# A change to a kernel

A Trainium2 kernel in raw Bass. Each change is traced through the code before it is run; then its result is given, and at the end why.

## The inputs

From the reference program:

~~~python
kernel_name = 'mk_sandwich_d1_jaxref_r4_f94bd4'
~~~

The reference program's inputs, by name, type and shape:

~~~text
L0_attn_hidden_states: float32 [4, 1024, 256]
L0_attn_Wq: float32 [256, 256]
L0_attn_Wk: float32 [256, 256]
L0_attn_Wv: float32 [256, 256]
L0_attn_Wb: float32 [4, 256]
L0_attn_conv_q: float32 [256, 4]
L0_attn_conv_k: float32 [256, 4]
L0_attn_conv_v: float32 [256, 4]
L0_attn_fir_s: float32 [4, 64, 3]
L0_attn_fir_m: float32 [4, 64, 15]
L0_attn_fir_l: float32 [4, 64, 63]
L0_attn_gate_w: float32 [4, 5, 256]
L0_attn_gate_b: float32 [4, 5]
L0_attn_log_temp: float32 [4, 1]
L0_attn_eps_param: float32 [4, 1]
L0_attn_norm_w: float32 [64]
L0_attn_Wo: float32 [256, 256]
L0_ffn_W_r: float32 [256, 256]
L0_ffn_W_k: float32 [256, 256]
L0_ffn_W_v: float32 [256, 256]
L0_ffn_mu_r: float32 [256]
L0_ffn_mu_k: float32 [256]
~~~

## The kernel

This version passes the check below. Parts that the changes do not touch are left out, as marked.

~~~python
from contextlib import ExitStack
import concourse.bass as bass
from concourse import mybir
F32 = mybir.dt.float32
ALU = mybir.AluOpType
ACT = mybir.ActivationFunctionType
AX = mybir.AxisListType.X
P = 128
B, L, D, H = 4, 1024, 256, 4
DK = D // H
C = 64
N = L // C
HALVES = D // P
PAIRS = H // 2
U = PAIRS * B
G4 = B
G5 = G4 + 1
BLK = B * N
TAPS = 4
PAD = TAPS - 1
LP = L + PAD
NG = 6
MS0 = 48
# ... lines 24 to 30 stand in the diff
C_R, C_ID, C_LOW, C_UP, C_NM1, C_HS, C_LV = 0, 64, 192, 256, 320, 384, 386
NCONST = C_LV + C * NL
NSMALL = 3 * HALVES * TAPS + 2 * HALVES + 1 + PAIRS * 5 + 2 * PAIRS
def build(nc, x, out, wgate, consts, smalls, wq, wk, wv, wo, wr, wfk, wfv, fl, fms):
    ctx = ExitStack()
    with ctx:
        def sb(name, shape):
            return ctx.enter_context(nc.sbuf_tensor(name, shape, F32))
        def sem(name):
            return ctx.enter_context(nc.semaphore(name))
        xnT_dram = nc.dram_tensor("xnT_scratch", (P, HALVES, B, LP), F32, kind="Internal").ap()
        v_dram = nc.dram_tensor("v_scratch", (N, P, U, DK), F32, kind="Internal").ap()
        cst = sb("cst", [P, NCONST])
        ident = cst[:, C_ID:C_ID + P]
        rstack = cst[:, C_R:C_R + C]
        low = cst[:, C_LOW:C_LOW + C]
# ... lines 47 to 49 left out
        twice = cst[:, C_R:C_R + P]
        def level_mask(l):
            return cst[:, C_LV + C * l:C_LV + C * (l + 1)]
        w = {k: sb("w_" + k, [P, HALVES, D]) for k in ("q", "k", "v", "o", "r", "fk", "fv")}
        w_gate = sb("w_gate", [P, HALVES, H * NG])
        small = sb("small", [P, NSMALL])
        conv_w = small[:, 0:24].rearrange("p (i h k) -> p i h k", i=3, h=HALVES)
        mu = small[:, 24:28].rearrange("p (i h) -> p i h", i=2)
        norm_w = small[:, 28:29]
        gb = small[:, 29:39].rearrange("p (r g) -> p r g", r=PAIRS)
        inv_temp = small[:, 39:41]
        mix_eps = small[:, 41:43]
        neg_half = sb("neg_half", [P, U])
        powers = sb("powers", [P, 2, U])
        mix_scale = sb("mix_scale", [P, PAIRS])
        gates = sb("gates", [P, NG, PAIRS, BLK])
# ... lines 66 to 76 stand in the diff
                n *= k
            view = whole[:, at[0]:at[0] + n]
            at[0] += n
            if len(shape) == 2:
                return view.rearrange("p (a b) -> p a b", b=shape[1])
            if len(shape) == 3:
                return view.rearrange("p (a b c) -> p a b c", b=shape[1], c=shape[2])
            return view
        M_TILES = L // P
        SA = 2 * M_TILES * D + HALVES * LP + HALVES * (C + L) + N * PAIRS * DK
        seq = sb("seq", [P, SA])
        sa = [0]
        xa = carve(seq, sa, M_TILES, D)
        xna = carve(seq, sa, M_TILES, D)
        xnT = carve(seq, sa, HALVES, LP)
        vT = carve(seq, sa, HALVES, C + L)
        vb = carve(seq, sa, N, PAIRS, DK)
# ... lines 94 to 100 stand in the diff
        rs_a = sb("rs_a", [P, M_TILES])
        cva = sb("cva", [P, 2, 256])
        ac = [0]
        def take(*shape):
            return carve(arena, ac, *shape)
        xwin, v_c, cv, kq, sq = take(HALVES, B, C + PAD), take(U, DK), take(4, B, C), take(U, 2, C), take(2 * U, C)
        Mt, Mc, X2, rest = (take(U, C) for _ in range(4))
        Z, Pm = (take(2 * G5, C) for _ in range(2))
        vp, S, ut, ov, o1, o2, osq, oT = (take(U, DK) for _ in range(8))
        x_in, t1, x1, xn2, th, f2, t3, y_out = (take(2, D) for _ in range(8))
        xf = take(HALVES, B, C + 1)
        dx, xr, xk, rl, ka = (take(HALVES, B * C) for _ in range(5))
        ssel, rk = take(2, U), take(2, U)
        rr, d2, qs, oms, ro = (take(1, U) for _ in range(5))
        ss64 = take(4 * U)[0:C]
        bn, mv, ve, rs = take(3, 2, 6), take(3, 2, 2), take(3, 2), take(3, 2)
        assert ac[0] <= A_V + A_T and sc[0] <= SA
        bank = [ctx.enter_context(nc.psum_tensor(f"bank{i}", [P, 512], F32)) for i in range(8)]
        s = {n: sem(n) for n in (
            "consts_in", "weights_in", "half_set", "pads_set",
            "xa_in", "a_stats", "a_rs", "a_normed", "a_xT", "a_xT_out", "a_xT_stored", "a_proj",
# ... lines 122 to 128 stand in the diff
            "umm", "ut", "state", "omm", "S", "o1", "o2", "osq", "oms", "ro", "obd", "oT_mm", "oT",
            "ymm", "st1", "r1", "t1", "x1", "st2", "r2", "xn2", "xT", "halo", "xf", "dx", "mix",
            "rmm", "kmm", "th", "rl", "ka", "vmm", "f2", "st3", "r3", "t3", "y_out", "stored")}
        block = ctx.enter_context(nc.Block())
        x4 = x.rearrange("b (n t) c -> b n t c", t=C)
        out4 = out.rearrange("b (n t) c -> b n t c", t=C)
        UPPER = [slice(0, 32), slice(64, 96)]
        HH = [slice(0, 64), slice(64, 128)]
        N_W = 7 + 1 + 1
        def alone(eng):
            eng.nop(nofuse=True)
        def grp(g):
            return slice(G4 * g, G4 * g + G4)
        def padded(g):
            return slice(G5 * g, G5 * g + G4)
        def units(ap, k=C):
            return ap.rearrange("p (u k) -> p u k", k=k)
        @block.sync
        def _(sp):
            xam = [x[b].rearrange("(m p) c -> p m c", p=P) for b in range(B)]
            sp.dma_start(xa, xam[0]).then_inc(s["xa_in"], 16)
            sp.dma_start(cst[:, :], consts).then_inc(s["consts_in"], 16)
            for key, src in (("v", wv), ("q", wq), ("k", wk), ("o", wo), ("r", wr), ("fk", wfk), ("fv", wfv)):
# ... lines 152 to 169 stand in the diff
                sp.dma_start(xnT_dram[:, :, b, :], xnT).then_inc(s["a_xT_stored"], 16)
            def v_store(b):
                sp.wait_ge(s["a_vb"], b * 16 + 16)
                alone(sp)
                for pr in range(PAIRS):
                    sp.dma_start(v_dst[:, pr, b], vb[:, :, pr, :]).then_inc(s["a_vb_stored"], 16)
            def sequence(b):
                xT_store(b)
                sp.wait_ge(s["a_normed"], b * 8 + 8)
                alone(sp)
                sp.dma_start(xa, x_flat[:, b + 1]).then_inc(s["xa_in"], 16)
                v_store(b)
            sequence(0)
            with sp.Fori(1, B - 1) as b:
# ... lines 184 to 194 stand in the diff
                for hf in range(HALVES):
                    sp.dma_start(xwin[:, hf], xnT_dram[:, hf, :, bass.ds(n * C, C + PAD)]).then_inc(s["window_in"], 16)
            def values_in(n):
                sp.wait_ge(s["vp"], n * 1)
                alone(sp)
                sp.wait_ge(s["ov"], n * 2)
                alone(sp)
                sp.dma_start(v_c, v_dram[n]).then_inc(s["v_in"], 16)
            def rows_in(n):
                sp.wait_ge(s["x1"], n * 1)
                alone(sp)
                for bb in range(2):
                    for j in range(2):
                        sp.dma_start(x_in[HH[bb], j, :], x4[2 * j + bb, n]).then_inc(s["x_in"], 16)
            def rows_out(n):
                sp.wait_ge(s["y_out"], n * 1 + 1)
                alone(sp)
# ... lines 212 to 218 stand in the diff
            values_in(0)
            rows_in(0)
            window_in(1)
            values_in(1)
            def chunk_step(n):
                window_in(n + 2)
                values_in(n + 2)
                rows_in(n + 1)
                rows_out(n)
            chunk_step(0)
            with sp.Fori(1, N - 2) as n:
                chunk_step(n)
            rows_in(N - 1)
            rows_out(N - 2)
            rows_out(N - 1)
            sp.wait_ge(s["stored"], 64 * N)
        @block.gpsimd
        def _(pool):
            pool.memset(neg_half[:, :], -0.5).then_inc(s["half_set"], 1)
            pool.memset(powers[:, 0], 0.5).then_inc(s["half_set"], 1)
            pool.memset(powers[:, 1], -0.5).then_inc(s["half_set"], 1)
            pool.memset(xnT[:, :, 0:PAD], 0.0).then_inc(s["pads_set"], 1)
            pool.memset(vT[:, :, 0:C], 0.0).then_inc(s["pads_set"], 1)
            pool.memset(arena[:, A_V:A_V + A_T], 0.0).then_inc(s["toep_zero"], 1)
            half8 = neg_half[:, 0:U].rearrange("p (a u) -> p a u", a=1)
            pool.wait_ge(s["half_set"], 3)
            def sequence(b):
                pool.wait_ge(s["a_stats"], b * 3 + 3)
                pool.tensor_tensor(rs_a[:, :], ve_a[:, :], neg_half[:, 0:M_TILES], ALU.pow).then_inc(s["a_rs"], 1)
            sequence(0)
            with pool.Fori(1, B) as b:
                sequence(b)
            pool.wait_ge(s["a_win"], 8 * B)
            pool.wait_ge(s["a_gate"], B)
# ... lines 253 to 270 stand in the diff
            pool.memset(xf, 0.0).then_inc(s["state_zero"], 1)
            pool.memset(Z, 0.0).then_inc(s["pad_zero"], 1)
            pool.memset(Pm, 0.0).then_inc(s["pad_zero"], 1)
            pool.wait_ge(s["state_zero"], 1)
            def row_gate(g, n):
                return gates[:, g, :, :].rearrange("p r (b n) -> p (r b) n", n=N)[:, :, bass.ds(n, 1)]
            def norms(n):
                pool.wait_ge(s["ssel"], n * 2 + 2)
                pool.wait_ge(s["norms"], n * 2)
                pool.wait_ge(s["vp"], n * 1)
                pool.tensor_tensor(rk, ssel, powers[:, :, :], ALU.pow).then_inc(s["norms"], 1)
                pool.wait_ge(s["norms"], n * 2 + 1)
                pool.wait_ge(s["o1"], n * 1)
                pool.tensor_tensor(qs.rearrange("p a (u o) -> p (a u) o", o=1), row_gate(3, n),
                                   rk[:, 1].rearrange("p (u o) -> p u o", o=1), ALU.mult).then_inc(s["norms"], 1)
            def values(n):
# ... lines 287 to 289 left out
                pool.tensor_tensor(vp, v_c, rk[:, 0].rearrange("p (u o) -> p u o", o=1).broadcast_to((P, U, DK)),
                                   ALU.mult).then_inc(s["vp"], 1)
            def direct(n):
                pool.wait_ge(s["v_in"], n * 16 + 16)
                local = fir[:, :, :, :].rearrange("p d r (b n) -> p (r b) d n", n=N)[:, :, :, bass.ds(n, 1)]
                pool.wait_ge(s["o2"], n * 1)
                pool.tensor_tensor(ov, v_c, row_gate(4, n).broadcast_to((P, U, DK)), ALU.mult).then_inc(s["ov"], 1)
                pool.wait_ge(s["ov"], n * 2 + 1)
                ov4 = ov.rearrange("p u (d o) -> p u d o", o=1)
                pool.tensor_tensor(ov4, ov4, local, ALU.add).then_inc(s["ov"], 1)
            def power(n, src_sem, per, dst_sem, dst, src, k):
                pool.wait_ge(s[src_sem], n * per + per)
                pool.tensor_tensor(dst, src, half8 if k == U else neg_half[:, 0:k], ALU.pow).then_inc(s[dst_sem], 1)
# ... lines 303 to 307 left out
            def output(n):
                pool.wait_ge(s["t3"], n * 1 + 1)
                pool.wait_ge(s["stored"], n * 64)
                pool.tensor_tensor(y_out, t3, x1, ALU.add).then_inc(s["y_out"], 1)
# ... lines 312 to 335 left out
        def _(act):
            act.wait_ge(s["weights_in"], 16 * N_W)
            act.wait_ge(s["pads_set"], 2)
            def a_xT_out(b, q):
# ... lines 340 to 344 left out
                act.activation(xnT[:, :, PAD + 256 * q:PAD + 256 * q + 256],
                               bank[q % 2][:, :].rearrange("p (h t) -> p h t", h=HALVES), ACT.Copy).then_inc(s["a_xT_out"], 1)
            def a_tap(b, i):
                act.wait_ge(s["a_proj"], b * 8 + i + 1)
                act.wait_ge(s["a_vT"], b * 8 + (i - 1 if i >= 2 else 0))
                act.activation(cva[:, i % 2, :], bank[2 + i % 2][:, PAD:PAD + 256], ACT.Copy,
# ... lines 351 to 356 left out
            def a_win_out(b, i):
                act.wait_ge(s["a_win"], b * 8 + i + 1)
                act.activation(vwin[:, P * (i % 2):P * (i % 2) + P, bass.ds(b * N + 4 * (i // 2), 4)],
                               bank[4 + i % 2][:, :].rearrange("p (k c) -> p c k", k=4), ACT.Copy).then_inc(s["a_win_out"], 1)
            def a_vb(b, i):
                q, pr = i // 2, i % 2
                act.wait_ge(s["a_vb_stored"], b * 32)
                act.wait_ge(s["a_win"], b * 8 + i + 1)
                for hh in range(2):
                    act.activation(vb[HH[hh], 4 * q:4 * q + 4, pr, :], units(bank[4 + pr][64:128, :], P)[:, :, HH[hh]],
                                   ACT.Copy).then_inc(s["a_vb"], 1)
# ... lines 368 to 374 left out
                        a_xT_out(b, q + 2)
                    a_silu(b, 2 * q)
                    a_silu(b, 2 * q + 1)
                    if q >= 1:
                        for i in (2 * q - 2, 2 * q - 1):
                            a_win_out(b, i)
                            a_vb(b, i)
                for i in (6, 7):
                    a_win_out(b, i)
                    a_vb(b, i)
            sequence(0)
            with act.Fori(1, B) as b:
                sequence(b)
            act.activation(inv_temp[:, :], inv_temp[:, :], ACT.Exp, scale=-1.0).then_inc(s["g_exp"], 1)
            act.wait_ge(s["a_gate_out"], 8 * B)
# ... lines 390 to 397 stand in the diff
                act.activation(cv[:, t], bank[t % 2][:, 0:B * (C + PAD)].rearrange("p (b t) -> p b t", b=B)[:, :, PAD:],
                               ACT.Copy, scale=conv_w[:, 1 - t // 2, t % 2, PAD:PAD + 1]).then_inc(s["tap"], 1)
            def silu(n, t):
                kind, g = t // 2, t % 2
                act.wait_ge(s["conv"], n * 12 + 3 * t + 3)
                act.wait_ge(s["gram"], n * 2)
                if kind == 0:
                    act.wait_ge(s["ktr"], n * 2)
                    act.wait_ge(s["ks_mm"], n * 1)
                else:
                    act.wait_ge(s["omm"], n * 1)
                act.wait_ge(s["square"], n * 4)
                for hh in range(2):
                    act.activation((kT_bd, qT_bd)[kind][HH[hh], grp(g), HH[hh]], cv[HH[hh], t], ACT.Silu).then_inc(s["bd"], 1)
                act.activation(kq[:, grp(g), kind, :], cv[:, t], ACT.Silu).then_inc(s["silu"], 1)
# ... lines 413 to 418 left out
            def blocks(dst, src, g, done):
                for hh in range(2):
                    act.activation(dst[HH[hh], grp(g), HH[hh]], src[HH[hh]], ACT.Copy).then_inc(done, 1)
# ... lines 422 to 429 left out
            def kbd_out(n, g):
                act.wait_ge(s["state"], n * 1)
                act.wait_ge(s["ktr"], n * 2 + g + 1)
                act.activation(k_bd[:, grp(g), :], units(bank[g][:, :], P), ACT.Copy).then_inc(s["kbd"], 1)
            def u_out(n):
                act.wait_ge(s["umm"], n * 1 + 1)
                act.activation(ut, units(bank[4][:, :]), ACT.Copy).then_inc(s["ut"], 1)
            def state_out(n):
                act.wait_ge(s["state"], n * 1 + 1)
                act.wait_ge(s["omm"], n * 1 + 1)
                act.activation(S, units(bank[7][:, :]), ACT.Copy).then_inc(s["S"], 1)
# ... lines 441 to 443 left out
            def oT_out(n):
                act.wait_ge(s["oT_mm"], n * 1 + 1)
                act.activation(oT, units(bank[4][:, :]), ACT.Copy, scale=norm_w[:, 0:1]).then_inc(s["oT"], 1)
            def xf_out(n):
                act.wait_ge(s["xT"], n * 1 + 1)
                act.wait_ge(s["halo"], n * 1 + 1)
                for hf in range(HALVES):
                    act.activation(xf[:, hf, :, 1:], bank[4][:, 256 * hf:256 * hf + 256].rearrange("p (b t) -> p b t", b=B),
                                   ACT.Copy).then_inc(s["xf"], 1)
# ... lines 453 to 522 left out
        def _(dve):
            dve.wait_ge(s["weights_in"], 16 * N_W)
            dve.wait_ge(s["consts_in"], 16)
            def a_row_stats(b):
# ... lines 527 to 537 left out
                nc.vector.tensor_scalar(ve_a[:, :].rearrange("p (m o) -> p m o", o=1), mv_a[:, :, 1:2], EPS, None,
                                        ALU.add).then_inc(s["a_stats"], 1)
            def a_norm(b):
                dve.wait_ge(s["a_rs"], b * 1 + 1)
                dve.wait_ge(s["a_xT"], b * 4)
                for m in range(M_TILES):
                    nc.vector.tensor_scalar(xna[:, m, :], xa[:, m, :], mv_a[:, m, 0:1], rs_a[:, m:m + 1],
                                            ALU.subtract, ALU.mult).then_inc(s["a_normed"], 1)
            def a_conv(b, q):
                for j in range(PAD):
                    for i in range(2):
# ... lines 549 to 552 left out
                        nc.vector.scalar_tensor_tensor(cva[:, i, :], bank[2 + i][:, j:j + 256],
                                                       conv_w[:, 2, i, j:j + 1], cva[:, i, :],
                                                       ALU.mult, ALU.add).then_inc(s["a_conv"], 1)
            def a_gates(b):
                dve.wait_ge(s["a_gate"], b * 1 + 1)
                dst = gates.rearrange("p g r (b m two) -> p b g r m two", b=B, two=2)
                for par in range(2):
                    src = bank[6][HH[par], 0:M_TILES * H * NG].rearrange("p (m h g) -> p h g m", h=H, g=NG)
                    for hh in range(2):
                        for pr in range(PAIRS):
                            nc.vector.tensor_copy(dst[HH[hh], b, :, pr, :, par], src[:, 2 * pr + hh]).then_inc(s["a_gate_out"], 1)
# ... lines 564 to 578 left out
            def then(ins):
                steps[0] += 1
                ins.then_inc(s["g_step"], 1)
                dve.wait_ge(s["g_step"], steps[0])
            mixing = gates[:, 0:5]
            mx4 = gmax[:, :, :].rearrange("p r (w o) -> p o r w", o=1).broadcast_to((P, 5, PAIRS, BLK))
# ... lines 585 to 587 left out
            then(nc.vector.tensor_scalar(mix_scale[:, :], mix_eps[:, :], -5.0, 1.0, ALU.mult, ALU.add))
            for g in range(5):
                for pr in range(PAIRS):
                    last = nc.vector.tensor_scalar(gates[:, g, pr, :], gates[:, g, pr, :], gb[:, pr, g:g + 1],
                                                   inv_temp[:, pr:pr + 1], ALU.add, ALU.mult)
            then(last)
            then(nc.vector.tensor_reduce(gmax[:, :, :], mixing.rearrange("p g r w -> p r w g"), AX, ALU.max))
            then(nc.vector.tensor_tensor(mixing, mixing, mx4, ALU.subtract))
            assert steps[0] == G_SHIFTED
            dve.wait_ge(s["g_exp"], 3)
            then(nc.vector.tensor_reduce(gmax[:, :, :], mixing.rearrange("p g r w -> p r w g"), AX, ALU.add))
            then(nc.vector.reciprocal(gmax[:, :, :], gmax[:, :, :]))
            for pr in range(PAIRS):
                last = nc.vector.tensor_scalar(gmax[:, pr, :], gmax[:, pr, :], mix_scale[:, pr:pr + 1], None, ALU.mult)
            then(last)
            then(nc.vector.tensor_tensor(mixing, mixing, mx4, ALU.mult))
            for pr in range(PAIRS):
                last = nc.vector.tensor_scalar(mixing[:, :, pr, :], mixing[:, :, pr, :], mix_eps[:, pr:pr + 1], None, ALU.add)
            then(last)
# ... lines 607 to 628 stand in the diff
                size = LEVELS[l]
                if size == C // 2:
                    return ap[:, :, size:]
                return ap.rearrange("p u (k two s) -> p u k two s", two=2, s=size)[:, :, :, 1]
            def over(ap, u=G4):
                return ap.rearrange("p (o k) -> p o k", o=1).broadcast_to((ap.shape[0], u, C))
            def per_row(ap, g=None):
                v = ap.rearrange("p a (u o) -> p (a u) o", o=1)
                return v.broadcast_to((P, U, C)) if g is None else v[:, grp(g)].broadcast_to((P, G4, C))
            def conv(n, t):
                ps = bank[t % 2][:, 0:B * (C + PAD)].rearrange("p (b t) -> p b t", b=B)
                for j in range(PAD):
                    if j == 0:
                        dve.wait_ge(s["tap"], n * 4 + t + 1)
                    else:
                        dve.wait_ge(s["conv"], n * 12 + 3 * t + j)
                    nc.vector.scalar_tensor_tensor(cv[:, t], ps[:, :, j:j + C], conv_w[:, 1 - t // 2, t % 2, j:j + 1],
                                                   cv[:, t], ALU.mult, ALU.add).then_inc(s["conv"], 1)
            def sumsq_out(n):
                dve.wait_ge(s["sumsq"], n * 1 + 1)
                dve.wait_ge(s["both_mm"], n * 1)
                nc.vector.tensor_scalar(ss64.rearrange("p (a h) -> p a h", h=2),
                                        bank[1][0:C, :].rearrange("p (a w) -> p a w", w=32)[:, :, 0:2], L2EPS, None, ALU.add).then_inc(s["ss64"], 1)
            def norms_in(n):
# ... lines 653 to 656 left out
                for hh in range(2):
                    nc.vector.tensor_copy(ssel[HH[hh]].rearrange("p a (u o) -> p a u o", o=1),
                                          src[HH[hh], :, :, hh:hh + 1]).then_inc(s["ssel"], 1)
            def k_rate(n):
                dve.wait_ge(s["ssel"], n * 2 + 2)
                nc.vector.reciprocal(rr[:, 0], ssel[:, 0]).then_inc(s["rate"], 1)
                beta = gates[:, 5, :, :].rearrange("p r (b n) -> p (r b) n", n=N)[:, :, bass.ds(n, 1)]
                dve.wait_ge(s["rate"], n * 2 + 1)
                dve.wait_ge(s["zbd"], n * 4)
                nc.vector.tensor_tensor(d2.rearrange("p a (u o) -> p (a u) o", o=1), beta,
                                        rr.rearrange("p a (u o) -> p (a u) o", o=1), ALU.mult).then_inc(s["rate"], 1)
            def m_lower(n, g):
                dve.wait_ge(s["gram"], n * 2 + g + 1)
                dve.wait_ge(s["mc"], n * 2)
                nc.vector.tensor_tensor(Mt[:, grp(g)], units(bank[2 + g][:, :], P)[:, :, 0:C], over(low),
                                        ALU.mult).then_inc(s["mt"], 1)
            def m_scaled(n, g):
# ... lines 674 to 677 left out
                nc.vector.tensor_tensor(Mc[:, grp(g)], Mt[:, grp(g)], per_row(d2, g), ALU.mult).then_inc(s["mc"], 1)
            def x_first(n, g):
# ... lines 680 to 682 left out
                nc.vector.tensor_tensor(X2[:, grp(g)], Mc[:, grp(g)], over(negpairs), ALU.mult).then_inc(s["x2"], 1)
                dve.wait_ge(s["x2"], n * 4 + 2 * g + 1)
                nc.vector.tensor_tensor(X2[:, grp(g)], X2[:, grp(g)], over(rstack), ALU.add).then_inc(s["x2"], 1)
# ... lines 686 to 688 left out
            def at_parts(n, g):
                dve.wait_ge(s["gram"], n * 2 + g + 1)
                dve.wait_ge(s["omm"], n * 1)
                for hh in range(2):
                    nc.vector.tensor_tensor(atT_bd[HH[hh], grp(g), HH[hh]], units(bank[2 + g][HH[hh], :], P)[:, :, C:P],
                                            over(up[HH[hh]]), ALU.mult).then_inc(s["at"], 1)
            def p_masked(n, l, g):
                dve.wait_ge(s["mm1"], n * 2 * NL + 2 * l + g + 1)
                for q in UPPER if l == NL - 1 else (slice(0, P),):
                    last = nc.vector.tensor_tensor(changed(Pm[q, padded(g)], l),
                                                   changed(units(bank[2 + g][q, :], P)[:, :, 0:C], l),
                                                   changed(over(level_mask(l)[q]), l), ALU.mult)
# ... lines 701 to 707 left out
            def x_next(n, l, g):
                dve.wait_ge(s["z"], n * 12 + 2 * (l + 1) + g + 1)
                for hh in range(2):
                    nc.vector.transpose(X_bd[HH[hh], grp(g), HH[hh]], Z[HH[hh], padded(g)]).then_inc(s["xbd"], 1)
            def z_scaled(n, g):
                dve.wait_ge(s["z"], n * 12 + 10 + g + 1)
                dve.wait_ge(s["umm"], n * 1)
                for hh in range(2):
                    nc.vector.tensor_tensor(Z_bd[HH[hh], grp(g), HH[hh]], Z[HH[hh], padded(g)], per_row(d2, g)[HH[hh]],
                                            ALU.mult).then_inc(s["zbd"], 1)
# ... lines 718 to 722 left out
            def o_scaled(n):
# ... lines 724 to 726 left out
                nc.vector.tensor_tensor(o1, units(bank[5][:, :]), per_row(qs), ALU.mult).then_inc(s["o1"], 1)
            def o_summed(n):
# ... lines 729 to 731 left out
                nc.vector.tensor_tensor(o2, o1, ov, ALU.add).then_inc(s["o2"], 1)
            def o_meansq(n):
                dve.wait_ge(s["osq"], n * 1 + 1)
                nc.vector.tensor_reduce(oms[:, 0], osq, AX, ALU.add).then_inc(s["oms"], 1)
                dve.wait_ge(s["oms"], n * 2 + 1)
                nc.vector.tensor_scalar(oms[:, 0], oms[:, 0], 1.0 / DK, EPS, ALU.mult, ALU.add).then_inc(s["oms"], 1)
            def o_normed(n):
                dve.wait_ge(s["ro"], n * 1 + 1)
                for hh in range(2):
                    nc.vector.tensor_tensor(o_bd[HH[hh], :, HH[hh]], o2[HH[hh]], per_row(ro)[HH[hh]], ALU.mult).then_inc(s["obd"], 1)
            def row_stats(n, i, name, src, eps, normed):
# ... lines 743 to 753 left out
                nc.vector.tensor_scalar(ve[:, i].rearrange("p (j o) -> p j o", o=1), mv[:, i, :, 1:2], eps, None,
                                        ALU.add).then_inc(s[name], 1)
            def row_norm(n, i, dst, src, name):
                for j in range(2):
                    last = nc.vector.tensor_scalar(dst[:, j, :], src[:, j, :], mv[:, i, j, 0:1], rs[:, i, j:j + 1],
                                                   ALU.subtract, ALU.mult)
# ... lines 760 to 763 left out
            def residual(n):
# ... lines 765 to 770 left out
                nc.vector.tensor_tensor(x1, t1, x_in, ALU.add).then_inc(s["x1"], 1)
# ... lines 772 to 783 left out
            def mix(n, i, dst):
# ... lines 785 to 787 left out
                for hf in range(HALVES):
                    nc.vector.scalar_tensor_tensor(dst[:, hf].rearrange("p (b t) -> p b t", b=B),
                                                   dx[:, hf].rearrange("p (b t) -> p b t", b=B), mu[:, i, hf:hf + 1],
                                                   xf[:, hf, :, 0:C], ALU.mult, ALU.add).then_inc(s["mix"], 1)
            def ffn_out(n):
# ... lines 793 to 795 left out
                nc.vector.scalar_tensor_tensor(f2, th, 1.0, bank[6][:, :].rearrange("p (j c) -> p j c", j=2),
                                               ALU.add, ALU.mult).then_inc(s["f2"], 1)
# ... lines 798 to 930 left out
        def _(pe):
            mm = nc.tensor.matmul
            pe.wait_ge(s["consts_in"], 16)
            pe.wait_ge(s["weights_in"], 16 * N_W)
            def a_xT(b, q):
                pe.wait_ge(s["a_normed"], b * 8 + 2 * q + 2)
                pe.wait_ge(s["a_xT_out"], b * 4 + (q - 1 if q >= 1 else 0))
                for hf in range(HALVES):
                    for k in range(2):
                        last = nc.tensor.transpose(bank[q % 2][:, 256 * hf + P * k:256 * hf + P * k + P],
                                                   xna[:, 2 * q + k, P * hf:P * hf + P], ident)
                last.then_inc(s["a_xT"], 1)
            def a_proj(b, q):
                pe.wait_ge(s["a_xT_out"], b * 4 + q + 1)
                for oh in range(2):
                    i = 2 * q + oh
                    pe.wait_ge(s["a_conv"], b * 24 + (6 * (q - 1) + 5 + oh if i >= 2 else 0))
                    for kh in range(HALVES):
                        last = mm(bank[2 + oh][:, 0:PAD + 256], w["v"][:, kh, P * oh:P * oh + P],
                                  xnT[:, kh, 256 * q:256 * q + 256 + PAD], start=(kh == 0), stop=(kh == 1))
                    last.then_inc(s["a_proj"], 1)
            def a_win(b, i):
                q, pr = i // 2, i % 2
# ... lines 954 to 956 left out
                for k in range(4):
                    at_ = C * (4 * q + k)
                    last = nc.tensor.transpose(bank[4 + pr][:, P * k:P * k + P], vT[:, pr, at_:at_ + P], ident)
                last.then_inc(s["a_win"], 1)
            def a_gate(b):
                pe.wait_ge(s["a_gate_out"], b * 8)
                for m in range(M_TILES):
                    for kh in range(HALVES):
                        last = mm(bank[6][:, H * NG * m:H * NG * (m + 1)], xnT[:, kh, PAD + P * m:PAD + P * m + P],
# ... lines 966 to 974 left out
                a_win(b, 1)
                a_xT(b, 3)
                a_proj(b, 2)
                a_win(b, 2)
                a_win(b, 3)
                a_proj(b, 3)
                a_win(b, 4)
                a_win(b, 5)
                a_gate(b)
                a_win(b, 6)
                a_win(b, 7)
            sequence(0)
            with pe.Fori(1, B) as b:
                sequence(b)
            pe.wait_ge(s["a_win_out"], 8 * B)
# ... lines 990 to 1013 stand in the diff
            def proj(n, kind, g):
                if kind == 0:
                    pe.wait_ge(s["window_in"], n * 32 + 32)
                    pe.wait_ge(s["kbd"], n * 2)
                else:
                    pe.wait_ge(s["conv"], n * 12 + 3 * g + 3)
                for kh in range(HALVES):
                    last = mm(bank[g][:, 0:B * (C + PAD)], w["kq"[kind]][:, kh, P * g:P * g + P],
                              xwin[:, kh], start=(kh == 0), stop=(kh == 1))
                last.then_inc(s["proj"], 1)
            def sumsq(n):
                pe.wait_ge(s["square"], n * 4 + 4)
                pe.wait_ge(s["conv"], n * 12 + 12)
                for a in range(2 * U):
                    last = mm(bank[1][0:C, 32 * a:32 * a + 32], sq[:, a], headsel, start=True, stop=True)
                last.then_inc(s["sumsq"], 1)
            def sums_twice(n):
                pe.wait_ge(s["ss64"], n * 1 + 1)
                mm(bank[1][:, 0:4 * U], twice[0:C, :], ss64, start=True, stop=True).then_inc(s["both_mm"], 1)
            def k_turn(n, g):
# ... lines 1034 to 1036 left out
                for u in range(G4):
                    last = nc.tensor.transpose(bank[g][:, P * u:P * u + P], kT_bd[:, G4 * g + u, :], ident)
                last.then_inc(s["ktr"], 1)
            def gram(n, g):
                pe.wait_ge(s["silu"], n * 4 + 4)
                pe.wait_ge(s["z"], n * 12)
                for u in range(G4):
                    last = mm(bank[2 + g][:, P * u:P * u + P], kT_bd[:, G4 * g + u, :], kq[:, G4 * g + u],
                              start=True, stop=True)
                last.then_inc(s["gram"], 1)
            def mz(n, l, g):
# ... lines 1048 to 1052 left out
                for u in range(G4):
                    if l == NL - 1:
                        for q in UPPER:
                            last = mm(bank[2 + g][q, P * u + 32:P * u + C], M_bd[:, G4 * g + u, q],
                                      Z[:, G5 * g + u, 32:C], start=True, stop=True)
                    else:
                        last = mm(bank[2 + g][:, P * u:P * u + P], M_bd[:, G4 * g + u, :],
                                  Z[:, G5 * g + u:G5 * g + u + 2, :], start=True, stop=True)
                last.then_inc(s["mm1"], 1)
            def zp(n, l, g):
# ... lines 1063 to 1067 left out
                for u in range(G4):
                    if l == NL - 1:
                        for q in UPPER:
                            last = mm(bank[2 + g][q, P * u + 32:P * u + C], X_bd[:, G4 * g + u, q],
                                      Pm[:, G5 * g + u, 32:C], start=True, stop=True)
                    else:
                        last = mm(bank[2 + g][:, P * u:P * u + P], X_bd[:, G4 * g + u, :],
                                  Pm[:, G5 * g + u:G5 * g + u + 2, :], start=True, stop=True)
                last.then_inc(s["mm2"], 1)
            def scan_k(n):
# ... lines 1078 to 1080 left out
                for u in range(U):
                    last = mm(bank[4][:, C * u:C * u + C], kT_bd[:, u, :], S[:, u, :], start=True, stop=True)
                last.then_inc(s["ks_mm"], 1)
            def scan_u(n):
                pe.wait_ge(s["zbd"], n * 4 + 4)
                pe.wait_ge(s["rest"], n * 1 + 1)
                for u in range(U):
                    last = mm(bank[4][:, C * u:C * u + C], Z_bd[:, u, :], rest[:, u, :], start=True, stop=True)
                last.then_inc(s["umm"], 1)
            def scan_state(n):
                pe.wait_ge(s["ut"], n * 1 + 1)
                pe.wait_ge(s["kbd"], n * 2 + 2)
                for u in range(U):
                    last = mm(bank[7][:, C * u:C * u + C], k_bd[:, u, :], ut[:, u, :], start=False, stop=False,
                              skip_group_check=True)
                last.then_inc(s["state"], 1)
            def scan_o(n):
# ... lines 1098 to 1102 left out
                for u in range(U):
                    mm(bank[5][:, C * u:C * u + C], qT_bd[:, u, :], S[:, u, :], start=True, stop=False)
                    last = mm(bank[5][:, C * u:C * u + C], atT_bd[:, u, :], ut[:, u, :], start=False, stop=True)
                last.then_inc(s["omm"], 1)
            def o_turn(n):
                pe.wait_ge(s["obd"], n * 2 + 2)
                for u in range(U):
                    last = mm(bank[4][:, C * u:C * u + C], o_bd[:, u, :], rstack, start=True, stop=True)
                last.then_inc(s["oT_mm"], 1)
            def tokens(lhs, wt, dst, k_first=0):
                for j in range(2):
                    for kh in range(HALVES):
                        last = mm(dst[:, 256 * j:256 * j + 256], lhs[:, kh, P * j:P * j + P], wt[:, kh, :],
                                  start=(kh == 0), stop=(kh == 1))
                return last
            def y_rows(n):
                pe.wait_ge(s["oT"], n * 1 + 1)
                pe.wait_ge(s["o1"], n * 1 + 1)
                tokens(oT.rearrange("p (r b) t -> p r (b t)", r=PAIRS), w["o"], bank[5]).then_inc(s["ymm"], 1)
            def x_turn(n):
                pe.wait_ge(s["xn2"], n * 1 + 1)
                pe.wait_ge(s["oT"], n * 1 + 1)
                for hf in range(HALVES):
                    for j in range(2):
                        last = nc.tensor.transpose(bank[4][:, 256 * hf + P * j:256 * hf + P * j + P],
                                                   xn2[:, j, P * hf:P * hf + P], ident)
                last.then_inc(s["xT"], 1)
            def ffn_k(n):
                pe.wait_ge(s["mix"], n * 4 + 2)
                pe.wait_ge(s["t1"], n * 1 + 1)
                for oh in range(2):
                    for kh in range(HALVES):
                        last = mm(bank[5][:, 256 * oh:256 * oh + 256], w["fk"][:, kh, P * oh:P * oh + P], xk[:, kh, :],
# ... lines 1136 to 1230 left out
def constants():
    import numpy as np
    c = np.zeros((P, NCONST), np.float32)
    i = np.arange(P) % C
    j = np.arange(C)
    c[:, C_ID:C_ID + P] = np.eye(P)
    c[:, C_R:C_R + C] = i[:, None] == j[None, :]
    c[:, C_LOW:C_LOW + C] = i[:, None] > j[None, :]
    c[:, C_UP:C_UP + C] = i[:, None] <= j[None, :]
    c[:, C_NM1:C_NM1 + C] = -1.0 * ((i[:, None] // 2 == j[None, :] // 2) & (i[:, None] > j[None, :]))
    for l, size in enumerate(LEVELS):
        same = i[:, None] // (2 * size) == j[None, :] // (2 * size)
        c[:, C_LV + C * l:C_LV + C * (l + 1)] = same & (i[:, None] // size % 2 == 0) & (j[None, :] // size % 2 == 1)
    c[:, C_HS] = np.arange(P) < C
    c[:, C_HS + 1] = np.arange(P) >= C
    return c
def kernel(**inputs):
    import numpy as np
# ... lines 1249 to 1260 stand in the diff
        "x": g["attn_hidden_states"],
        "wgate": np.concatenate([g["attn_gate_w"], g["attn_Wb"][:, None, :]], axis=1).reshape(H * NG, D).T,
        "consts": constants(),
        "wq": g["attn_Wq"].T, "wk": g["attn_Wk"].T, "wv": g["attn_Wv"].T, "wo": g["attn_Wo"].T,
        "wr": g["ffn_W_r"].T, "wfk": g["ffn_W_k"].T, "wfv": g["ffn_W_v"].T,
        "smalls": np.concatenate([
            *(g[k].reshape(HALVES, P, TAPS).transpose(1, 0, 2).reshape(P, -1) for k in ("attn_conv_q", "attn_conv_k", "attn_conv_v")),
            *(g[k].reshape(HALVES, P).T for k in ("ffn_mu_r", "ffn_mu_k")),
            np.tile(g["attn_norm_w"], 2)[:, None],
            *(per_head(g[k]) for k in ("attn_gate_b", "attn_log_temp", "attn_eps_param"))], axis=1),
        "fl": padded(g["attn_fir_l"]),
        "fms": np.stack([padded(g["attn_fir_m"]), padded(g["attn_fir_s"])]),
    }
    arrays = {k: np.ascontiguousarray(v) for k, v in arrays.items()}
    nc = bacc.Bacc("TRN2", target_bir_lowering=False, num_devices=1)
    a = {k: nc.dram_tensor(k, v.shape, F32, kind="ExternalInput").ap() for k, v in arrays.items()}
    out = nc.dram_tensor("out", (B, L, D), F32, kind="ExternalOutput").ap()
    build(nc, a["x"], out, *(a[k] for k in (
        "wgate", "consts", "smalls", "wq", "wk", "wv", "wo", "wr", "wfk", "wfv", "fl", "fms")))
    r = run_bass_kernel_spmd(nc, [arrays], core_ids=[0])
    return r.results[0]["out"]
~~~

## The check

Each version is built for the chip and then run in the instruction-level simulator with its race detector on. The run must end, and the outputs must be finite and agree with the reference within bounds. A version can fail by a data race, a semaphore race, a deadlock, NaN or inf, wrong values, a read of memory that it has not written, or a refusal by the build. The simulator fills memory that was never written with NaN and refuses most reads of bytes that still belong to an earlier tile. The race detector takes semaphore waits and drains, with what follows from them, as order. Queue order serves between TensorE's matmuls and transposes, except in the row-tile case below; on another engine it does not order a compute instruction's write after an earlier compute instruction's read, whatever the distance. It also counts as data races, when nothing orders them, two engines on one PSUM bank and 32-partition quadrant, reads included; two matmuls from different row tiles of one tiling mode into one bank and quadrant; and two Pool instructions in which different Q7 cores both read or both write the same 16 partitions, the cores being counted from each operand's start partition. A wait on an engine's compute instruction covers its earlier compute instructions. Most reads of SBUF or PSUM bytes last written under another tensor's name are refused, padding included.

## Change 1, to the kernel above

~~~diff
--- before.py
+++ after.py
@@ -24,7 +24,11 @@
 ROWS = 2 * P - C
 LEVELS = (2, 4, 8, 16, 32)
 NL = len(LEVELS)
-GC = 64
+GC = 32
+NF = 3
+TILES = D // 4
+PER = GC // 4
+ROW = NF * C
 FG = D // GC
 EPS, L2EPS = 1e-5, 1e-6
 G_SHIFTED, G_STEPS = 5, 11
@@ -66,11 +70,10 @@
         gmax = sb("gmax", [P, PAIRS, BLK])
         fir = sb("fir", [P, DK, PAIRS, BLK])
         A_V = BLK * D
-        A_T = 3 * C * GC
+        A_T = 2 * NF * C * GC
         arena = sb("arena", [P, A_V + A_T])
         vwin = arena[:, 0:A_V].rearrange("p (c w) -> p c w", w=BLK)
-        toep_l = arena[:, A_V:A_V + C * GC].rearrange("p (t c) -> p t c", c=GC)
-        toep_ms = arena[:, A_V + C * GC:A_V + A_T].rearrange("p (f t c) -> p f t c", f=2, c=GC)
+        toep = arena[:, A_V:A_V + A_T].rearrange("p (i f t c) -> p i f t c", i=2, f=NF, c=GC)
         def carve(whole, at, *shape):
             n = 1
             for k in shape:
@@ -94,7 +97,8 @@
         sc = [0]
         kT_bd, qT_bd, k_bd, atT_bd, M_bd, X_bd, Z_bd, o_bd = (carve(seq, sc, U, P) for _ in range(8))
         bd_all = seq[:, 0:sc[0]]
-        fprod = carve(seq, sc, 2, 512)
+        fprod = carve(seq, sc, 3, 2 * ROW)
+        fgate = carve(seq, sc, PAIRS, 2 * ROW)
         stats_a = sb("stats_a", [P, M_TILES, 6])
         mv_a = sb("mv_a", [P, M_TILES, 2])
         ve_a = sb("ve_a", [P, M_TILES])
@@ -122,7 +126,7 @@
             "a_tap", "a_conv", "a_vT", "a_win", "a_win_out", "a_vb", "a_vb_stored", "a_gate",
             "a_gate_out",
             "g_step", "g_exp",
-            "toep_zero", "toep_l_in", "toep_ms_in", "fir_mm", "fir_prod", "fir_sum",
+            "toep_zero", "toep_even_in", "toep_odd_in", "fir_mm", "fir_prod", "fir_turn", "fir_out", "fgate_mm", "fgate",
             "bd_zero", "state_zero", "pad_zero", "window_in", "v_in", "x_in", "proj", "tap", "conv", "silu", "square", "bd",
             "sumsq", "ss64", "both_mm", "ssel", "norms", "rate", "vp", "ov", "ktr", "kbd", "gram", "mt", "mc", "x2", "at",
             "mbd", "xbd0", "z", "mm1", "pm", "mm2", "xbd", "zbd", "ks_mm", "rest",
@@ -152,18 +156,18 @@
                 sp.dma_start(w[key][:, :, :], src.rearrange("(h p) d -> p h d", p=P)).then_inc(s["weights_in"], 16)
             sp.dma_start(w_gate[:, :, :], wgate.rearrange("(h p) d -> p h d", p=P)).then_inc(s["weights_in"], 16)
             sp.dma_start(small[:, :], smalls).then_inc(s["weights_in"], 16)
-            def load_l(g):
-                sp.dma_start(toep_l, runs(fl[g], 0, P)).then_inc(s["toep_l_in"], 16)
-            def load_ms(g):
+            def load(g):
+                landed = s["toep_odd_in" if g % 2 else "toep_even_in"]
+                sp.dma_start(toep[:, g % 2, 0], runs(fl[g], 0, P)).then_inc(landed, 16)
                 for i in range(2):
-                    sp.dma_start(toep_ms[MS0:P, i], runs(fms[i, g], MS0, P - MS0)).then_inc(s["toep_ms_in"], 16)
+                    sp.dma_start(toep[MS0:P, g % 2, 1 + i], runs(fms[i, g], MS0, P - MS0)).then_inc(landed, 16)
             def runs(taps, first, rows):
-                return bass.AP(taps.tensor, taps.offset + (first + C - 1) * GC, [[GC, rows], [-GC, C], [1, GC]])
+                return bass.AP(taps.tensor, taps.offset + (P - first) * GC, [[-GC, rows], [GC, C], [1, GC]])
             x_flat = x.rearrange("b (m p) c -> p b m c", p=P)
             v_dst = v_dram.rearrange("n p (r b) d -> p r b n d", b=B)
             sp.wait_ge(s["toep_zero"], 1)
-            load_l(0)
-            load_ms(0)
+            load(0)
+            load(1)
             def xT_store(b):
                 sp.wait_ge(s["a_xT_out"], b * 4 + 4)
                 alone(sp)
@@ -184,11 +188,9 @@
                 sequence(b)
             xT_store(B - 1)
             v_store(B - 1)
-            for g in range(1, FG):
-                sp.wait_ge(s["fir_mm"], g * 12 - 8)
-                load_l(g)
-                sp.wait_ge(s["fir_mm"], g * 12)
-                load_ms(g)
+            for g in range(2, FG):
+                sp.wait_ge(s["fir_mm"], (g - 1) * PER)
+                load(g)
             def window_in(n):
                 sp.wait_ge(s["proj"], n * 4)
                 alone(sp)
@@ -212,7 +214,7 @@
                 for bb in range(2):
                     for j in range(2):
                         sp.dma_start(out4[2 * j + bb, n], y_out[HH[bb], j, :]).then_inc(s["stored"], 16)
-            sp.wait_ge(s["fir_mm"], 12 * FG)
+            sp.wait_ge(s["fir_mm"], TILES)
             sp.wait_ge(s["a_xT_stored"], 16 * B)
             sp.wait_ge(s["a_vb_stored"], 32 * B)
             window_in(0)
@@ -253,18 +255,8 @@
             pool.wait_ge(s["a_xT_stored"], 16 * B)
             pool.wait_ge(s["a_vb_stored"], 32 * B)
             pool.memset(bd_all, 0.0).then_inc(s["bd_zero"], 1)
-            for g in range(FG):
-                for f in range(1, 3):
-                    for j in range(4):
-                        q = 8 * g + 4 * (f - 1) + j
-                        acc = fir[:, 32 * (g % 2) + 8 * j:32 * (g % 2) + 8 * j + 8, g // 2, :]
-                        pool.wait_ge(s["fir_prod"], 12 * g + 4 * f + j + 1)
-                        if f == 2:
-                            pool.wait_ge(s["fir_sum"], q - 3)
-                        pool.tensor_tensor(acc, acc, fprod[:, q % 2, :].rearrange("p (c w) -> p c w", w=BLK),
-                                           ALU.add).then_inc(s["fir_sum"], 1)
-            pool.wait_ge(s["fir_mm"], 12 * FG)
-            pool.wait_ge(s["fir_sum"], 8 * FG)
+            pool.wait_ge(s["fir_mm"], TILES)
+            pool.wait_ge(s["fir_out"], TILES // 4)
             pool.wait_ge(s["g_step"], G_STEPS)
             pool.wait_ge(s["bd_zero"], 1)
             pool.memset(S, 0.0).then_inc(s["S"], 1)
@@ -390,8 +382,15 @@
             act.activation(gates[:, 5], gates[:, 5], ACT.Tanh, scale=0.5).then_inc(s["g_exp"], 1)
             act.wait_ge(s["g_step"], G_SHIFTED)
             act.activation(gates[:, 0:5], gates[:, 0:5], ACT.Exp).then_inc(s["g_exp"], 1)
-            act.wait_ge(s["fir_mm"], 12 * FG)
             act.wait_ge(s["bd_zero"], 1)
+            for pr in range(PAIRS):
+                act.wait_ge(s["fgate_mm"], pr + 1)
+                act.activation(fgate[:, pr, :], bank[6 + pr][:, 0:2 * ROW], ACT.Copy).then_inc(s["fgate"], 1)
+            for m in range(TILES // 4):
+                act.wait_ge(s["fir_turn"], 4 * m + 4)
+                act.activation(fir[:, 8 * (m % 8):8 * (m % 8) + 8, m // 8, :],
+                               bank[4 + m % 2][:, :].rearrange("p (d w) -> p d w", w=BLK), ACT.Copy).then_inc(s["fir_out"], 1)
+            act.wait_ge(s["fir_mm"], TILES)
             def tap(n, t):
                 act.wait_ge(s["proj"], n * 4 + t + 1)
                 act.wait_ge(s["silu"], n * 4)
@@ -607,22 +606,14 @@
             then(nc.vector.tensor_scalar(gates[:, 5], gates[:, 5], 0.5, 0.5, ALU.mult, ALU.add))
             assert steps[0] == G_STEPS
             dve.wait_ge(s["bd_zero"], 1)
-            for g in range(FG):
-                for f in range(3):
-                    wt = gates[:, 2 - f, g // 2, :].rearrange("p (o w) -> p o w", o=1).broadcast_to((P, 8, BLK))
-                    for j in range(4):
-                        k = 12 * g + 4 * f + j
-                        q = 8 * g + 4 * (f - 1) + j
-                        dve.wait_ge(s["fir_mm"], k + 1)
-                        if f == 0:
-                            dst = fir[:, 32 * (g % 2) + 8 * j:32 * (g % 2) + 8 * j + 8, g // 2, :]
-                        else:
-                            dst = fprod[:, q % 2, :].rearrange("p (c w) -> p c w", w=BLK)
-                            if q >= 2:
-                                dve.wait_ge(s["fir_sum"], q - 1)
-                        nc.vector.tensor_tensor(dst, bank[k % 8][:, :].rearrange("p (c w) -> p c w", w=BLK), wt,
-                                                ALU.mult).then_inc(s["fir_prod"], 1)
-            dve.wait_ge(s["fir_mm"], 12 * FG)
+            dve.wait_ge(s["fgate"], PAIRS)
+            for q in range(TILES):
+                dve.wait_ge(s["fir_mm"], q + 1)
+                if q >= 3:
+                    dve.wait_ge(s["fir_turn"], q - 2)
+                nc.vector.tensor_tensor(fprod[:, q % 3, :], bank[q % 4][:, 0:2 * ROW], fgate[:, q // (TILES // 2), :],
+                                        ALU.mult).then_inc(s["fir_prod"], 1)
+            dve.wait_ge(s["fir_mm"], TILES)
             dve.wait_ge(s["bd_zero"], 1)
             dve.wait_ge(s["pad_zero"], 2)
             def changed(ap, l):
@@ -990,24 +981,46 @@
             pe.wait_ge(s["a_gate_out"], 8 * B)
             pe.wait_ge(s["a_conv"], 24 * B)
             pe.wait_ge(s["a_vb"], 16 * B)
-            for g in range(FG):
-                for f in range(3):
-                    if f == 0:
-                        pe.wait_ge(s["toep_l_in"], 16 * (g + 1))
-                    elif f == 1:
-                        pe.wait_ge(s["toep_ms_in"], 32 * (g + 1))
-                    toep = toep_l if f == 0 else toep_ms[:, f - 1]
-                    for j in range(4):
-                        k = 12 * g + 4 * f + j
-                        if k >= 8:
-                            pe.wait_ge(s["fir_prod"], k - 7)
-                        for hh in range(2):
-                            for d in range(8):
-                                c = P * (g // 2) + 64 * hh + 32 * (g % 2) + 8 * j + d
-                                last = mm(bank[k % 8][HH[hh], BLK * d:BLK * d + BLK],
-                                          toep[:, :, 32 * hh + 8 * j + d], vwin[:, c, :], start=True, stop=True)
-                        last.then_inc(s["fir_mm"], 1)
-            pe.wait_ge(s["fir_prod"], 12 * FG)
+            def fir_tile(q):
+                g, pr, dp = q // PER, q // (TILES // 2), q % (TILES // 2)
+                if q % PER == 0:
+                    pe.wait_ge(s["toep_odd_in" if g % 2 else "toep_even_in"], 48 * (g // 2 + 1))
+                if q >= 4:
+                    pe.wait_ge(s["fir_prod"], q - 3)
+                for hh in range(2):
+                    for i in range(2):
+                        d = 2 * dp + i
+                        cin = (GC // 2) * hh + d % (GC // 2)
+                        last = mm(bank[q % 4][HH[i], ROW * hh:ROW * hh + ROW], vwin[:, P * pr + 64 * hh + d, :],
+                                  toep[:, g % 2, :, :, cin], start=True, stop=True)
+                last.then_inc(s["fir_mm"], 1)
+            def fir_turn(q):
+                pe.wait_ge(s["fir_prod"], q + 1)
+                if q % 4 == 0 and q >= 8:
+                    pe.wait_ge(s["fir_out"], q // 4 - 1)
+                tile = fprod[:, q % 3, :].rearrange("p (h f t) -> p h f t", h=2, f=NF)
+                for f in range(NF):
+                    last = mm(bank[4 + q // 4 % 2][:, P * (q % 4):P * (q % 4) + P], tile[:, :, f, :], ident,
+                              start=(f == 0), stop=(f == NF - 1))
+                last.then_inc(s["fir_turn"], 1)
+            def fir_gates(pr):
+                pe.wait_ge(s["g_step"], G_STEPS)
+                out_ = bank[6 + pr][:, 0:2 * ROW].rearrange("p (h f t) -> p h f t", h=2, f=NF)
+                for f in range(NF):
+                    both = gates[:, 2 - f, pr, :].rearrange("p (o w) -> p o w", o=1).broadcast_to((P, 2, BLK))
+                    last = mm(out_[:, :, f, :], both, ident, start=True, stop=True)
+                last.then_inc(s["fgate_mm"], 1)
+            LAG = 2
+            for q in range(TILES + LAG):
+                if q == 4:
+                    fir_gates(0)
+                    fir_gates(1)
+                if q < TILES:
+                    fir_tile(q)
+                if q >= LAG:
+                    fir_turn(q - LAG)
+            pe.wait_ge(s["fir_prod"], TILES)
+            pe.wait_ge(s["fir_out"], TILES // 4)
             pe.wait_ge(s["state_zero"], 1)
             for hf in range(HALVES):
                 mm(bank[7][:, 256 * hf:256 * hf + 256], ident, xf[:, 0, 0:B, 0:C], start=True, stop=True)
@@ -1249,12 +1262,12 @@
     import concourse.bacc as bacc
     from concourse.bass_utils import run_bass_kernel_spmd
     g = {k[3:]: np.asarray(v) for k, v in inputs.items()}
-    order = np.arange(D).reshape(PAIRS, 2, 2, 32).transpose(0, 2, 1, 3).reshape(D)
+    order = np.arange(D).reshape(PAIRS, 2, 2 * C // GC, GC // 2).transpose(0, 2, 1, 3).reshape(D)
     def padded(f):
         taps = f.reshape(D, -1)[order].T
         rows = np.zeros((ROWS, D), f.dtype)
         rows[P - taps.shape[0]:P] = taps
-        return rows.reshape(ROWS, FG, GC).transpose(1, 0, 2)
+        return rows[::-1].reshape(ROWS, FG, GC).transpose(1, 0, 2)
     def per_head(v):
         return np.repeat(v.reshape(PAIRS, 2, -1).transpose(1, 0, 2).reshape(2, -1), C, axis=0)
     arrays = {
~~~

### Trace

1. The diff, hunk by hunk.
- Constants: `GC` 64 to 32, so `FG = 8`; new `NF = 3`, `TILES = 64`, `PER = 8`, `ROW = 192`.
- Arena: `A_T = 2 * NF * C * GC`; one `toep` with two buffers and three filters replaces `toep_l` and `toep_ms`.
- `seq` carve: `fprod` becomes 3 slots of 384; new `fgate` is 2 by 384.
- Semaphores: `toep_even_in`, `toep_odd_in`, `fir_turn`, `fir_out`, `fgate_mm`, `fgate` come in; `fir_sum` and two others go.
- SP: `load(g)` makes three DMAs per group, with a reversed `runs` pattern; reloads wait on `fir_mm`.
- Pool: the accumulation loop goes; waits become `fir_mm` 64 and `fir_out` 16.
- ACT: copies banks 6 and 7 into `fgate`, and banks 4 and 5 into `fir`.
- DVE: 64 products from banks 0 to 3 into `fprod`.
- PE: `fir_tile`, `fir_turn`, `fir_gates`, interleaved with `LAG = 2`.
- Host: `order` follows the new `GC`, rows are reversed.

2. Space. `A_T` is 2·3·64·32 = 12288 words, as before (3·64·64). In `seq`, eight block tiles take 8·8·128 = 8192, `fprod` 1152, `fgate` 768: 10112 in all. `SA` is 4096 + 2054 + 2176 + 2048 = 10374. The assertion `sc[0] <= SA` holds.

3. Reuse of `seq`. `fprod` starts at word 8192 and `fgate` ends at 10112, so they lie over the tail of `vT` (6150 to 8326) and over `vb` (8326 to 10374). Could a late read of `vb` or `vT` be overwritten? Pool waits `a_win` at 8·B and `a_vb_stored` at 32·B before `bd_zero`, and both ACT and DVE wait `bd_zero` before writing. Closed.

4. Loads. Old row index was first + 63 + r − t; reversed it is 191 − that = 128 − first − r + t, which is `(P - first) * GC` with steps −GC and +GC. The extremes are row 1 and row 191 of 192, in bounds. Rows 0 to 47 of filters 1 and 2 keep zeros from the `toep_zero` memset, which spans both buffers. Group 2 reloads the even buffer after `fir_mm` 8, exactly the end of group 0. Each parity semaphore gains 48 per group, and the wait for a group is `48 * (g // 2 + 1)`: 48, 96, 144, 192. A later group's DMAs start only after PE passed the earlier wait, so increments do not mix. Closed.

5. Channel indices. For q = 37: g = 4, pr = 1, dp = 5, d = 10 or 11, cin = 16·hh + 10 or 11. `order` puts pair 1, block 0, head hh, offset 10 in group 4 at 16·hh + 10. These agree. For q = 63: g = 7, d = 62 and 63, block 3, offsets 14 and 15. Right.

6. Values. `fir_tile` gives window w on partition 64·i + w, columns (hh, f, t). `fir_gates` transposes `gates[:, 2 - f, pr]`, doubled for i, to columns (h, t) for each f. `fir_turn` multiplies the product by `ident`, summing f in PSUM, giving partition 64·h + t and columns (i, w). ACT copies bank columns (j, i, w) to d = 8·(m % 8) + 2j + i. At m = 15 that is d 56 to 63 of pair 1. The arithmetic is consistent. `start=(f == 0)` clears bits over the whole bank but, as the Trainium skill's PSUM page states, not data, and earlier columns of the bank are already complete.

7. Operands. The stationary operands `both` (step 0 doubled) and `tile[:, :, f, :]`, and the split output `out_[:, :, f, :]`, have one more free dimension than the matching operand. Each takes its partitions from dim 0 with 128 columns, and the output stays in one bank of 384 used words. The printed lines do not show how the builder compares shapes; every element count agrees.

8. Banks at the start. Before the first tile PE waits `a_win_out`, `a_gate_out`, `a_conv` and `a_vb`, which cover banks 2 to 6. Banks 0 and 1 were last read by `a_xT_out` copies, whose counts PE waited for in `a_proj`. Nothing from the front phase remains unread.

9. Steady reuse, if the pipeline runs. `fir_tile(q)` waits `fir_prod` q − 3, so the product that read bank q % 4 is done. DVE at q waits `fir_turn` q − 2, so slot q % 3 is free. `fir_turn` at q = 8 waits `fir_out` 1, so bank 4 is evacuated. For q = 62 and 63 the same counts hold. No reuse is open.

10. Start of the pipeline: who lets the first product run? DVE has `dve.wait_ge(s["fgate"], PAIRS)` before its loop, so `fir_prod` stays 0 until `fgate` is 2. ACT raises `fgate` only after `act.wait_ge(s["fgate_mm"], pr + 1)`. PE raises `fgate_mm` only in `fir_gates`, called under `if q == 4:`.

11. PE's issue order from `for q in range(TILES + LAG)`:
- q = 0: `fir_tile(0)`; waits the even loads at 48.
- q = 1: `fir_tile(1)`; no `fir_prod` wait, since q is below 4.
- q = 2: `fir_tile(2)`, then `if q >= LAG` gives `fir_turn(0)`, whose first line is `pe.wait_ge(s["fir_prod"], q + 1)`, that is `fir_prod >= 1`.
- q = 3 would be `fir_tile(3)` and `fir_turn(1)`.
- q = 4 would be `fir_gates(0)` and `fir_gates(1)`.

`fir_turn(0)` stands ahead of both calls of `fir_gates` in the one PE stream.

12. Can another increment free PE? In the printed code the only producer of `fir_prod` is the DVE multiply, behind the `fgate` wait. The only producer of `fgate` is the ACT copy, behind `fgate_mm`. The Trainium skill's tensor-engine page allows only an LDWEIGHTS to be pulled ahead of matmuls in flight; matmuls keep program order, so the gate matmuls cannot pass the wait. The cycle is PE on `fir_prod` 1, DVE on `fgate` 2, ACT on `fgate_mm` 1, PE again. It does not depend on timing.

13. Could something fail before this point? Only tiles 0 to 2 run, into banks 0 to 2, with their loads and `vwin` waited for. The gate computation on DVE and ACT keeps its steps and `g_step` counts. SP stalls at `fir_mm` 8 with 3 reached, and Pool stalls at `fir_mm` 64; both are consequences.

14. Weighing. Layout, counts, aliasing and steady-state reuse are consistent; a builder refusal over operand shapes in step 7 is a small remainder. The start-up order is certain to stop: the first `fir_turn` needs a product that needs gates PE would transpose two trips later. The forecast is a deadlock.

Verdict before the run: it deadlocks (chance of passing: 3 in 100).

### Result

The version was refused by the build.

~~~text
AssertionError: matmul: the stationary operand (lhsT) lowers to [[10374, 128], [192, 2], [1, 64]], which must be a [K, M] pattern with exactly one free dimension (got 3 dims including the partition dim); slice or rearrange lhsT so its free dims merge (the compiler back end: "RHS AP can only have one free dimension")
  line 1291, in kernel: build(nc, a["x"], out, *(a[k] for k in (
  line 921, in build: @block.tensor
  line 1021, in _: fir_turn(q - LAG)
  line 1003, in fir_turn: last = mm(bank[4 + q // 4 % 2][:, P * (q % 4):P * (q % 4) + P], tile[:, :, f, :], ident,
~~~

## Trying a fix

The message refuses the stationary operand of `fir_turn`. `tile[:, :, f, :]` keeps both heads at one filter: step `ROW` = 192, count 2, then step 1, count 64. Since 192 is not 64, the two free dimensions cannot merge, while the build allows one. The change's slot layout (h, f, t) sets this off. Step 7 saw the extra dimension but did not settle it. The same slip stands in `fir_gates`: `both` repeats 64 words with step 0. A repair needs 64-column stationary operands, written to each half's partitions; this keeps the product layout and also permits plain contiguous outputs. The refusal came while building, before the cycle of steps 10 to 12 could run: `fir_turn(0)` at q = 2 precedes `fir_gates` at q = 4. The gates must move ahead of the first turn.

~~~diff
--- before.py
+++ after.py
@@ -1000,18 +1000,21 @@
                     pe.wait_ge(s["fir_out"], q // 4 - 1)
                 tile = fprod[:, q % 3, :].rearrange("p (h f t) -> p h f t", h=2, f=NF)
-                for f in range(NF):
-                    last = mm(bank[4 + q // 4 % 2][:, P * (q % 4):P * (q % 4) + P], tile[:, :, f, :], ident,
-                              start=(f == 0), stop=(f == NF - 1))
+                for hh in range(2):
+                    for f in range(NF):
+                        last = mm(bank[4 + q // 4 % 2][HH[hh], P * (q % 4):P * (q % 4) + P], tile[:, hh, f, :], ident,
+                                  start=(f == 0), stop=(f == NF - 1))
                 last.then_inc(s["fir_turn"], 1)
             def fir_gates(pr):
                 pe.wait_ge(s["g_step"], G_STEPS)
-                out_ = bank[6 + pr][:, 0:2 * ROW].rearrange("p (h f t) -> p h f t", h=2, f=NF)
                 for f in range(NF):
-                    both = gates[:, 2 - f, pr, :].rearrange("p (o w) -> p o w", o=1).broadcast_to((P, 2, BLK))
-                    last = mm(out_[:, :, f, :], both, ident, start=True, stop=True)
+                    for hh in range(2):
+                        for i in range(2):
+                            at_ = ROW * hh + C * f
+                            last = mm(bank[6 + pr][HH[i], at_:at_ + C], gates[:, 2 - f, pr, :], ident[:, HH[hh]],
+                                      start=True, stop=True)
                 last.then_inc(s["fgate_mm"], 1)
             LAG = 2
             for q in range(TILES + LAG):
-                if q == 4:
+                if q == LAG:
                     fir_gates(0)
                     fir_gates(1)
~~~

Every stationary operand of the two helpers now has one free dimension of 64, and outputs are contiguous. The three filters of a head accumulate in turn, and the heads use different quadrants, so a `start` disturbs no open sum. Gates are issued before `fir_turn(0)`, which breaks the cycle; each semaphore still gets one increment per call. The risk left is a value or reuse fault that the refusal hid, but the recount of indices, banks and loads found none. Chance of passing: 86 in 100.

The patched version was refused by the build.

~~~text
ValueError: I-64: neuron-cc cannot compile the DMA traced at kernel.py:161. Its source access pattern on fl is [[-32, 128], [1, 2048]] ([step, count] in elements, after Bass reshaped it to match the other side), starting at element 4096. Dim 0 has a step of -32, and only a later dim may step backwards through DRAM. Issue one DMA for each step of dim 0, or copy in forward order and reorder afterwards (a matmul with a flipped identity reverses the partitions of finite values).
  line 1296, in kernel: r = run_bass_kernel_spmd(nc, [arrays], core_ids=[0])
~~~

### A second try, on top of the first

The first refusal is gone: tracing reached the end, and another fault that it hid now shows. The call in `load` of `runs(fl[g], 0, P)` gives rows of step `-GC` = -32 over 128 partitions, starting at (P - 0) * 32 = 4096. The build merges [32, 64] and [1, 32] into [1, 2048] and refuses the negative step in dim 0. The change's new `runs`, paired with `rows[::-1]`, sets it off, and both `fms` loads share it. The Toeplitz tile, with t stored forward as here, needs source row first + 63 + r - t, so in these loads r and t step in opposite directions whether or not the host rows are reversed. The repair must put the backward step on t, a later dim: the earlier `runs` and unreversed rows do so, with equal values. Reversing partitions instead would also require flipping `vwin`.

~~~diff
--- before.py
+++ after.py
@@ -163,5 +163,5 @@
                     sp.dma_start(toep[MS0:P, g % 2, 1 + i], runs(fms[i, g], MS0, P - MS0)).then_inc(landed, 16)
             def runs(taps, first, rows):
-                return bass.AP(taps.tensor, taps.offset + (P - first) * GC, [[-GC, rows], [GC, C], [1, GC]])
+                return bass.AP(taps.tensor, taps.offset + (first + C - 1) * GC, [[GC, rows], [-GC, C], [1, GC]])
             x_flat = x.rearrange("b (m p) c -> p b m c", p=P)
             v_dst = v_dram.rearrange("n p (r b) d -> p r b n d", b=B)
@@ -1271,5 +1271,5 @@
         rows = np.zeros((ROWS, D), f.dtype)
         rows[P - taps.shape[0]:P] = taps
-        return rows[::-1].reshape(ROWS, FG, GC).transpose(1, 0, 2)
+        return rows.reshape(ROWS, FG, GC).transpose(1, 0, 2)
     def per_head(v):
         return np.repeat(v.reshape(PAIRS, 2, -1).transpose(1, 0, 2).reshape(2, -1), C, axis=0)
~~~

The source now steps forward over partitions and backward over t, the form the passing kernel used. Rows run from 0 to 190 of 192 for `fl`, and 48 to 190 for `fms`, in bounds. One load has 128 * 64 = 8192 runs of 32 words, about 512 per engine over 16 engines, far below 65,535. Double buffering, three-filter tiles and loads per group stay. The simulator has not yet run any patched version, so a hidden value or race fault is the risk left. Chance of passing: 87 in 100.

The patched version passed the check.

The pass confirms that the two refusals and the start-up cycle are gone; the patched version was not run on a chip. The patch cures the faults, though no run tested the `if q == LAG` move alone. It gives up the reversed host rows and 2048-word source runs. "A repair needs 64-column stationary operands" is too strong for `fir_turn`: with slots laid out (f, h, t) and one matmul per filter in `fir_tile`, both heads of a filter form one run of 128 words. "The repair must put the backward step on t" is false too: the message itself offers one DMA for each step of dim 0, or a forward copy with a later reorder. Nor would reversed partitions require flipping `vwin`, since, by the message, a matmul with a flipped identity can put the copied tile's partitions back in order.

## Why change 1 failed

The messages give both rules. Without DoubleRow, as here, a matmul's stationary operand may have only one free dimension, and two of more than one element merge only if the outer step equals the inner extent times its step. Before the change each Toeplitz column was a stationary operand with one stride.

A DMA through DRAM may not step backwards in dim 0, though a later dim may. Before the change `[[GC, rows], [-GC, C], [1, GC]]` kept the partitions forward and put the backward step on time.

On a chip. The build refuses this version, so no program exists and nothing reaches a chip.

The trace in hindsight. Step 7 went wrong. It saw that `both` and `tile[:, :, f, :]` carry an extra free dimension, then closed on "every element count agrees". It compared the operands with each other and never asked what lhsT alone may look like. In the passing kernel the printed stationary operands reduce to one run or stride, and `oT` is even regrouped with `"p (r b) t -> p r (b t)"`; that was the visible hint. Step 13 looked for an earlier failure only in the run, and step 14 ranked the refusal as a small remainder, although a build check precedes any run. The forecast and verdict of a deadlock were therefore wrong.

Step 4 closed the loads on row arithmetic and bounds. It named the steps −GC and +GC but did not ask which dim may step backwards, although the old pattern had its negative step on a later dim.

Steps 10 to 12 hold as a reading of the code, but that deadlock was not run: the builds before the last were refused, and the patched version issues both `fir_gates` calls ahead of `fir_turn(0)`.

To carry over. When a change gives a matmul a sliced or broadcast stationary operand, write out its [step, count] list and check that all free dims merge into one; for a changed DMA pattern, also check that dim 0 does not step backwards through DRAM. Do this before tracing semaphores, since a build refusal comes first.
